# A change to a kernel

A Trainium2 kernel in raw Bass. Each change is traced through the code before it is run; then its result is given, and at the end why.

## The inputs

The reference program's inputs, by name, type and shape:

~~~text
L0_attn_x: float32 [1, 2048, 128]
L0_attn_Wq: float32 [128, 128]
L0_attn_Wk: float32 [128, 128]
L0_attn_Wv: float32 [128, 128]
L0_attn_Wo: float32 [128, 128]
L0_attn_Wf1: float32 [128, 8]
L0_attn_Wf2: float32 [8, 128]
L0_attn_Wg1: float32 [128, 8]
L0_attn_Wg2: float32 [8, 128]
L0_attn_norm_weight: float32 [128]
L0_ffn_gate_w: float32 [8, 128]
L0_ffn_we_gate: float32 [8, 128, 344]
L0_ffn_we_up: float32 [8, 128, 344]
L0_ffn_we_down: float32 [8, 344, 128]
L0_ffn_sw_gate: float32 [128, 344]
L0_ffn_sw_up: float32 [128, 344]
L0_ffn_sw_down: float32 [344, 128]
~~~

## The kernel

This version passes the check below. Parts that the changes do not touch are left out, as marked.

~~~python
from contextlib import ExitStack
import concourse.bass as bass
from concourse import mybir
P = 128
F32 = mybir.dt.float32
F32R = mybir.dt.float32r
I32 = mybir.dt.int32
ALU = mybir.AluOpType
ACT = mybir.ActivationFunctionType
AX_X = mybir.AxisListType.X
CHUNK = 512
TILES = CHUNK // P
EPS = 1e-5
RSQRT_MAGIC = 0x5F3759DF
NEWTON_STEPS = 3
def build(nc, x, Wq, Wk, Wv, Wo, Wf1, Wf2, Wg1, Wg2, norm_weight, gate_w,
          we_gate, we_up, we_down, sw_gate, sw_up, sw_down, out):
    _, TOKENS, E = x.shape
    D = Wf1.shape[1]
    HEADS = E // D
    NE, _, FD = we_gate.shape
    NX = NE + 1
    CHUNKS = TOKENS // CHUNK
    SCALE = float(D) ** -0.5
    ROWS = [(j, min(P, FD - j)) for j in range(0, FD, P)]
    NJ = len(ROWS)
    STEPS = NX * NJ
    LO = 32
    STAGE = 2
    HEAD = 5
    EARLY_AT = {0: [0, 1], 1: [2], 2: [3], 4: [4], 7: [5], 8: [6], 10: [7], 12: [8], 13: [9], 16: [10],
                18: [11], 19: [12], 20: [13]}
    LATE_AT = {1: [14], 2: [15], 3: [16], 5: [17], 6: [18], 8: [19], 9: [20], 11: [21], 12: [22], 15: [23],
               17: [24], 19: [25]}
    END_AT = {STEPS - HEAD + 1: [0], STEPS - HEAD + 2: [1], STEPS - HEAD + 3: [2], STEPS - HEAD + 4: [3]}
    EARLY, LATE = range(0, 14), range(14, 26)
    LATE_STEP = {stage: slot + HEAD for slot, stages in LATE_AT.items() for stage in stages}
    assert E == P and TOKENS % CHUNK == 0 and STEPS % 3 == 0 and NE % 2 == 0
    with ExitStack() as ctx:
        def sb(name, shape, dt=F32):
            return ctx.enter_context(nc.sbuf_tensor(name, shape, dt))
        def bank(name):
            return ctx.enter_context(nc.psum_tensor(name, [P, CHUNK], F32))
        def sem(name):
            return ctx.enter_context(nc.semaphore(name))
        w_out = sb("w_out", [P, E])
        raw_fg1 = sb("raw_fg1", [P, 2, D])
        raw_fg2 = sb("raw_fg2", [D, 2, E])
        raw_route = sb("raw_route", [NE, E])
        norm_w = sb("norm_w", [P, 1])
        raw_gu = sb("raw_gu", [P, STAGE, 2, FD])
        raw_down = sb("raw_down", [P, STAGE, NJ, E])
        proj_hi = sb("proj_hi", [P, 4, E], F32R)
        proj_lo = sb("proj_lo", [P, 4, E], F32R)
        vrep_hi = sb("vrep_hi", [P, D, E], F32R)
        vrep_lo = sb("vrep_lo", [P, D, E], F32R)
        fg1_t = sb("fg1_t", [D, 2, E])
        route_t = sb("route_t", [P, NE])
# ... lines 59 to 63 left out
        head_of = sb("head_of", [P, HEADS])
        head_rows = sb("head_rows", [HEADS, P])
        pick_v = sb("pick_v", [P, D, E], F32R)
        pick_expert = sb("pick_expert", [LO + NE, NE, P], F32R)
        x_res = sb("x_res", [P, TOKENS // P, E])
        stats = sb("stats", [P, TOKENS // P, 6])
        x_mom = sb("x_mom", [P, TOKENS // P, 2])
        x_rs = sb("x_rs", [P, TOKENS // P])
        moments = sb("moments", [P, TILES, 2])
        var_eps = sb("var_eps", [P, TILES * HEADS])
# ... lines 74 to 78 left out
        xn_hi = sb("xn_hi", [P, CHUNK], F32R)
        xn_lo = sb("xn_lo", [P, CHUNK], F32R)
# ... lines 81 to 89 left out
        og = sb("og", [P, CHUNK])
        rs_rows = sb("rs_rows", [HEADS, CHUNK])
        turns = sb("turns", [P, CHUNK])
# ... lines 93 to 110 left out
        h_hi = sb("h_hi", [P, 3, CHUNK], F32R)
        h_lo = sb("h_lo", [P, 3, CHUNK], F32R)
        y_t = sb("y_t", [P, CHUNK])
        y_stats = sb("y_stats", [P, TILES, 6])
        y_mom = sb("y_mom", [P, TILES, 2])
        raw_qkv = y_t[:, 0:3 * E].rearrange("p (w e) -> p w e", w=3)
        pick_expert_f = xs[0:LO + NE].rearrange("p a b -> p (a b)").rearrange("p (e m) -> p e m", e=NE)
        gate_ps = [bank("gate_ps0"), bank("gate_ps1")]
        up_ps = [bank("up_ps0"), bank("up_ps1")]
        y_ps = bank("y_ps")
        w_ps = bank("w_ps")
        a_ps = bank("a_ps")
        o_ps = bank("o_ps")
        a_tok = a_ps[:].rearrange("p (i e) -> p i e", e=E)
        w_tok = w_ps[:].rearrange("p (i e) -> p i e", e=E)
        x_in_landed = [sem(f"x_in_landed{c}") for c in range(CHUNKS)]
        attn_w_landed = sem("attn_w_landed")
        small_w_landed = sem("small_w_landed")
        expert_landed = [sem(f"expert_landed{e}") for e in range(NX)]
        out_stored = sem("out_stored")
        pool_const = sem("pool_const")
        consts_made = sem("consts_made")
        stage_cleared = sem("stage_cleared")
        cw_cleared = sem("cw_cleared")
        keys_made = sem("keys_made")
        small_turned = sem("small_turned")
        small_copied = sem("small_copied")
        fg_composed = sem("fg_composed")
        attn_w_hi = sem("attn_w_hi")
        attn_w_ready = sem("attn_w_ready")
        pick_copied = sem("pick_copied")
# ... lines 142 to 144 left out
        xn_turned = sem("xn_turned")
        xn_hi_made = sem("xn_hi_made")
        xn_lo_made = sem("xn_lo_made")
        qk_projected = sem("qk_projected")
        qk_made = sem("qk_made")
        fg_projected = sem("fg_projected")
        fg_made = sem("fg_made")
        og_made = sem("og_made")
        sq_made = sem("sq_made")
        sq_summed = sem("sq_summed")
# ... lines 155 to 172 left out
        v_spread = sem("v_spread")
        kv_made = sem("kv_made")
        scanned = sem("scanned")
        carried = sem("carried")
        qs_made = sem("qs_made")
# ... lines 178 to 190 left out
        down_done = sem("down_done")
        y_copied = sem("y_copied")
        y_turned = sem("y_turned")
        y_read = sem("y_read")
        x_out_made = sem("x_out_made")
        x_chain = sem("x_chain")
        late_chain = sem("late_chain")
        y_chain = sem("y_chain")
        def atleast(eng, s, value):
            if not (isinstance(value, int) and value <= 0):
                eng.wait_ge(s, value)
        def cols(c):
            return bass.ds(c * CHUNK, CHUNK)
        def ff_cols(c):
            return bass.ds((c % 2) * CHUNK, CHUNK)
        def tile_of(buf, c, i):
            return buf[:, bass.ds(c * TILES + i, 1), :].squeeze(1)
        def tiles(c):
            return bass.ds(c * TILES, TILES)
        def three(out_ap, w_hi, w_lo, v_hi, v_lo, start=True, stop=True):
            nc.tensor.matmul(out_ap, w_hi, v_hi, start=start, stop=False)
            nc.tensor.matmul(out_ap, w_hi, v_lo, start=False, stop=False)
            return nc.tensor.matmul(out_ap, w_lo, v_hi, start=False, stop=stop)
# ... lines 214 to 226 left out
        def program(eng, feed_forward, late, early, end, expert=None, late_counted=None):
            split = 0
            for stage in EARLY:
                early(stage, 0)
                if expert and stage in (1, 3, 11, 12):
                    expert(split)
                    split += 1
            for stage in EARLY:
                if stage + LATE[0] in LATE:
                    late(stage + LATE[0], 0)
                early(stage, 1)
                if expert and stage % 2 == 1 and split < NX:
                    expert(split)
                    split += 1
            if late_counted:
                late_counted()
            for n in range(HEAD):
                feed_forward(n, 0, False)
            with eng.Fori(0, CHUNKS - 2) as c:
                round_of(c, feed_forward, late, early, end)
            round_of(CHUNKS - 2, feed_forward, late, None, end)
            for n in range(HEAD, STEPS):
                feed_forward(n, CHUNKS - 1, False)
            for n in range(2):
                feed_forward(n, CHUNKS, False)
            for stage in range(4):
                end(stage, CHUNKS - 1)
        def spread_bank(c, v):
            return gate_ps[0] if isinstance(c, int) and c < 2 and v % 2 else a_ps
        block = ctx.enter_context(nc.Block())
        @block.sync
        def _(sp):
            def load_expert(n):
                landed = expert_landed[n]
                gate, up, down = ((sw_gate, sw_up, sw_down) if n == 0
                                  else (we_gate[n - 1], we_up[n - 1], we_down[n - 1]))
                s = n % STAGE
                if n >= STAGE:
                    sp.wait_ge(expert_lo, n - STAGE + 1)
                sp.dma_start(raw_gu[:, s, 0, :], gate).then_inc(landed, 16)
                sp.dma_start(raw_gu[:, s, 1, :], up).then_inc(landed, 16)
                if n == 0:
                    sp.wait_ge(stage_cleared, 1)
                whole = FD // P * P
                sp.dma_start(raw_down[:, s, 0:FD // P, :],
                             down[0:whole, :].rearrange("(j p) e -> p j e", p=P)).then_inc(landed, 16)
                sp.dma_start(raw_down[0:FD - whole, s, FD // P, :], down[whole:FD, :]).then_inc(landed, 16)
            x_tok = x[0].rearrange("(i p) e -> p i e", p=P)
            sp.dma_start(x_res[:, 0:TILES, :], x_tok[:, 0:TILES, :]).then_inc(x_in_landed[0], 16)
            for i, w in enumerate((Wq, Wk, Wv)):
                sp.dma_start(raw_qkv[:, i, :], w).then_inc(attn_w_landed, 16)
            load_expert(0)
            for c in range(1, CHUNKS):
                sp.dma_start(x_res[:, c * TILES:(c + 1) * TILES, :],
                             x_tok[:, c * TILES:(c + 1) * TILES, :]).then_inc(x_in_landed[c], 16)
            for n in range(1, NX):
                load_expert(n)
            out_tok = out[0].rearrange("(i p) e -> p i e", p=P)
            with sp.Fori(0, CHUNKS) as c:
                sp.wait_ge(x_out_made, c + 1)
                sp.dma_start(out_tok[:, tiles(c), :], x_res[:, tiles(c), :]).then_inc(out_stored, 16)
            sp.wait_ge(out_stored, 16 * CHUNKS)
        @block.gpsimd
        def _(pool):
# ... lines 291 to 309 left out
            nc.gpsimd.affine_select(out=pick_expert_f, in_=pick_expert_f, compare_op=ALU.not_equal,
                                    fill=1.0, base=-LO, pattern=[[-1, NE], [0, P]],
                                    channel_multiplier=1).then_inc(consts_made, 1)
            nc.gpsimd.memset(raw_down[:], 0.0).then_inc(stage_cleared, 1)
            nc.gpsimd.memset(cw_rows[:].bitcast(F32), 0.0).then_inc(cw_cleared, 1)
            nc.gpsimd.memset(prob[:, :, NE:2 * NE], -1.0)
            nc.gpsimd.memset(keys[:], -1.0).then_inc(keys_made, 1)
            def early(s, c):
                if 5 <= s < 5 + D:
                    v = s - 5
                    pool.wait_ge(scanned, D * c + v + 1)
                    pool.nop(nofuse=True)
                    nc.gpsimd.tensor_copy(carry[:, v:v + 1], state[:, v % 2, CHUNK - 1:CHUNK]).then_inc(carried, 1)
                    pool.wait_ge(qs_hi_made, D * c + v + 1)
                    nc.gpsimd.tensor_tensor(qs_lo[:, v % 2, :], qs[:, v % 2, :], qs_hi[:, v % 2, :].bitcast(F32),
                                            ALU.subtract).then_inc(qs_lo_made, 1)
            def late(s, c):
                pass
            def end(s, c):
                pass
            def feed_forward(n, c, beside):
                if isinstance(c, int) and c == CHUNKS and n == 1:
                    return
                if n >= 1 or not (isinstance(c, int) and c == 0):
                    before = (n - 1) % STEPS
                    pool.wait_ge(h_hi_made, STEPS * c + n)
                    nc.gpsimd.tensor_tensor(h_lo[:, before % 3, :], h[:, before % 2, :],
                                            h_hi[:, before % 3, :].bitcast(F32),
                                            ALU.subtract).then_inc(h_lo_made, 1)
                e, j = divmod(n, NJ)
                if j == 1 and e < NE and not (isinstance(c, int) and c == CHUNKS):
                    pool.wait_ge(xs_hi_made, NE * c + e + 1)
                    nc.gpsimd.tensor_tensor(xs_lo[:, e % 2, :], xs[:, e % 2, :], xs_hi[:, e % 2, :].bitcast(F32),
                                            ALU.subtract).then_inc(xs_lo_made, 1)
            def expert(n):
                pool.wait_ge(expert_hi, n + 1)
                s = n % STAGE
                nc.gpsimd.tensor_tensor(gu_lo[:, n], raw_gu[:, s], gu_hi[:, n].bitcast(F32), ALU.subtract)
                nc.gpsimd.tensor_tensor(down_lo[:, n], raw_down[:, s], down_hi[:, n].bitcast(F32),
                                        ALU.subtract).then_inc(expert_lo, 1)
            program(pool, feed_forward, late, early, end, expert)
        @block.scalar
        def _(act):
            act.dma_start(raw_fg1[:, 0, :], Wf1).then_inc(small_w_landed, 16)
            act.dma_start(raw_fg1[:, 1, :], Wg1).then_inc(small_w_landed, 16)
            act.dma_start(raw_fg2[:, 0, :], Wf2).then_inc(small_w_landed, 16)
            act.dma_start(raw_fg2[:, 1, :], Wg2).then_inc(small_w_landed, 16)
            act.dma_start(raw_route[:], gate_w).then_inc(small_w_landed, 16)
            act.dma_start(norm_w[:], norm_weight.rearrange("(p a) -> p a", a=1)).then_inc(small_w_landed, 16)
            act.dma_start(w_out[:], Wo).then_inc(small_w_landed, 16)
            def copy(dst, src):
                return nc.scalar.activation(dst, src, ACT.Copy)
            def early(s, c):
                if s == 1:
                    act.wait_ge(xn_turned, c + 1)
                    atleast(act, v_spread, D * c)
                    copy(xn_hi[:], a_ps[:]).then_inc(xn_hi_made, 1)
                if s == 2:
                    act.wait_ge(qk_projected, c + 1)
                    atleast(act, qs_made, D * c)
                    nc.scalar.activation(q[:], a_ps[:], ACT.Silu)
                    nc.scalar.activation(k[:], o_ps[:], ACT.Silu).then_inc(qk_made, 1)
                if s == 3:
                    act.wait_ge(fg_projected, c + 1)
                    atleast(act, og_made, c)
                    nc.scalar.activation(f[:], a_ps[:], ACT.Sigmoid)
                    nc.scalar.activation(g[:], o_ps[:], ACT.Sigmoid).then_inc(fg_made, 1)
                if 5 <= s < 5 + D:
                    v = s - 5
                    act.wait_ge(qs_made, D * c + v + 1)
                    atleast(act, qs_summed, D * c + v - 1)
                    copy(qs_hi[:, v % 2, :], qs[:, v % 2, :]).then_inc(qs_hi_made, 1)
            def late(s, c):
                if s == 14:
                    act.wait_ge(og_made, c + 1)
                    atleast(act, logits_made, c)
                    nc.scalar.activation(turns[:], og[:], ACT.Square).then_inc(sq_made, 1)
                if s == 15:
                    act.wait_ge(rs_turned, c + 1)
# ... lines 389 to 404 left out
            def feed_forward(n, c, beside):
# ... lines 406 to 418 left out
                if j == 1 and e < NE:
                    act.wait_ge(xs_made, NE * c + e + 1)
                    atleast(act, up_done, STEPS * c + (NJ * e if e >= 2 else 0))
                    copy(xs_hi[:, e % 2, :], xs[:, e % 2, :]).then_inc(xs_hi_made, 1)
            def end(s, c):
                if s == 0:
                    act.wait_ge(down_done, STEPS * (c + 1))
                    copy(y_t[:], y_ps[:]).then_inc(y_copied, 1)
            def expert(n):
                act.wait_ge(expert_landed[n], 64)
                if n == 0:
                    act.wait_ge(stage_cleared, 1)
                s = n % STAGE
                copy(gu_hi[:, n], raw_gu[:, s])
                copy(down_hi[:, n], raw_down[:, s]).then_inc(expert_hi, 1)
            program(act, feed_forward, late, early, end, expert)
        @block.vector
        def _(dve):
            Y_LINKS = 3 + 1 + 3 * NEWTON_STEPS + 1
            per_chunk = {y_chain: Y_LINKS}
            done = {}
            def link(chain, c, ins):
                done[chain] = done.get(chain, 0) + 1
                ins.then_inc(chain, 1)
                dve.wait_ge(chain, c * per_chunk.get(chain, 0) + done[chain])
            def rsqrt(chain, c, out_ap, n):
                v, y, t, mh = var_eps[:, 0:n], out_ap, newton[:, 0:n], minus_half[:, 0:n]
                nc.vector.tensor_scalar(mh, v, -0.5, None, ALU.mult)
                link(chain, c, nc.vector.tensor_scalar(y.bitcast(I32), v.bitcast(I32), -0.5, float(RSQRT_MAGIC),
                                                       ALU.mult, ALU.add))
                for step in range(NEWTON_STEPS):
                    link(chain, c, nc.vector.tensor_tensor(t, y, y, ALU.mult))
                    link(chain, c, nc.vector.tensor_tensor(t, t, mh, ALU.mult))
                    last = nc.vector.scalar_tensor_tensor(y, t, 1.5, y, ALU.add, ALU.mult)
                    if step < NEWTON_STEPS - 1:
                        link(chain, c, last)
                return last
            def tile_stats(chain, c, src, mom, count=TILES):
                for i in range(count):
                    last = nc.vector.bn_stats(stats[:, i, :], src(i))
                link(chain, c, last)
                dve.nop(nofuse=True)
                for i in range(count):
                    last = nc.vector.bn_aggr(mom[:, i, :], stats[:, i, :])
                link(chain, c, last)
                link(chain, c, nc.vector.tensor_scalar(var_eps[:, 0:count], mom[:, 0:count, 1], EPS, None,
                                                       ALU.add))
            def normalise(dst, src, mean, rstd):
                for i in range(TILES):
                    last = nc.vector.tensor_scalar(dst[:, i, :], src(i), mean(i), rstd(i),
                                                   ALU.subtract, ALU.mult)
                return last
            def mean(i):
                return moments[:, i, 0:1]
            def rstd(i):
                return rs[:, i:i + 1]
            def spread(ap):
                return ap.unsqueeze(2).to_broadcast([P, TILES, NE])
            def early(s, c):
                if s == 0:
                    if isinstance(c, int) and c < 2:
                        at, count = (0, TILES) if c == 0 else (TILES, TOKENS // P - TILES)
                        for landed in x_in_landed[0:1] if c == 0 else x_in_landed[1:]:
                            dve.wait_ge(landed, 16)
                        tile_stats(x_chain, 0, lambda i: x_res[:, at + i, :], x_mom[:, at:at + count, :], count)
                        link(x_chain, 0, rsqrt(x_chain, 0, x_rs[:, at:at + count], count))
                    atleast(dve, xn_turned, c)
                    normalise(xn, lambda i: tile_of(x_res, c, i),
                              lambda i: x_mom[:, bass.ds(c * TILES + i, 1), 0:1].squeeze(1),
                              lambda i: x_rs[:, bass.ds(c * TILES + i, 1)]).then_inc(xn_made, 1)
                if s == 1:
                    dve.wait_ge(xn_hi_made, c + 1)
                    nc.vector.tensor_tensor(xn_lo[:], a_ps[:], xn_hi[:].bitcast(F32),
                                            ALU.subtract).then_inc(xn_lo_made, 1)
                if 4 <= s < 4 + D:
                    v = s - 4
                    if v == 0:
                        dve.wait_ge(qk_made, c + 1)
                        dve.wait_ge(fg_made, c + 1)
                    dve.wait_ge(v_spread, D * c + v + 1)
                    kv = spread_bank(c, v)
                    nc.vector.tensor_tensor(kv[:], kv[:], k[:], ALU.mult).then_inc(kv_made, 1)
                    dve.wait_ge(kv_made, D * c + v + 1)
                    atleast(dve, carried, D * c + v - 1)
                    first_state = 0.0 if isinstance(c, int) and c == 0 else carry[:, v:v + 1]
                    nc.vector.tensor_tensor_scan(state[:, v % 2, :], f[:], kv[:], first_state,
                                                 ALU.mult, ALU.add).then_inc(scanned, 1)
                    dve.wait_ge(scanned, D * c + v + 1)
                    atleast(dve, qs_lo_made, D * c + v - 1)
                    nc.vector.tensor_tensor(qs[:, v % 2, :], state[:, v % 2, :], q[:], ALU.mult).then_inc(qs_made, 1)
                if s == 13:
                    dve.wait_ge(qs_summed, D * c + D)
                    nc.vector.scalar_tensor_tensor(og[:], o_ps[:], SCALE, g[:], ALU.mult,
                                                   ALU.mult).then_inc(og_made, 1)
            def late(s, c):
                def lk(ins):
                    link(late_chain, c, ins)
                if s == 14:
                    dve.wait_ge(sq_summed, c + 1)
                    done[late_chain] = 0
                    lk(nc.vector.tensor_scalar(var_eps[:], w_ps[:, 0:TILES * HEADS], 1.0 / D, EPS,
                                               ALU.mult, ALU.add))
                    rsqrt(late_chain, c, rs[:], TILES * HEADS).then_inc(rs_made, 1)
                if s == 16:
                    dve.wait_ge(rs_spread, c + 1)
                    nc.vector.scalar_tensor_tensor(turns[:], og[:], norm_w[:], w_ps[:], ALU.mult,
                                                   ALU.mult).then_inc(on_made, 1)
                if s == 17:
                    dve.wait_ge(attn_projected, c + 1)
                    tile_stats(late_chain, c, lambda i: w_tok[:, i, :], moments)
                if s == 18:
                    lk(rsqrt(late_chain, c, rs[:, 0:TILES], TILES))
                    normalise(an, lambda i: w_tok[:, i, :], mean, rstd).then_inc(attn_read, 1)
                    dve.wait_ge(attn_read, c + 1)
                    lk(nc.vector.tensor_tensor(x_res[:, tiles(c), :], an[:], x_res[:, tiles(c), :],
# ... lines 534 to 587 left out
            def end(s, c):
                if s == 1:
                    dve.wait_ge(y_turned, c + 1)
                    done[y_chain] = 0
                    tile_stats(y_chain, c, lambda i: a_tok[:, i, :], moments)
                if s == 2:
                    link(y_chain, c, rsqrt(y_chain, c, rs[:, 0:TILES], TILES))
                if s == 3:
                    link(y_chain, c, normalise(an, lambda i: a_tok[:, i, :], mean, rstd))
                    nc.vector.tensor_tensor(x_res[:, tiles(c), :], an[:], x_res[:, tiles(c), :],
                                            ALU.add).then_inc(x_out_made, 1)
            def late_counted():
                per_chunk[late_chain] = done[late_chain]
            dve.wait_ge(attn_w_landed, 48)
            v_cols = raw_qkv[:, 2, :].rearrange("p (h v) -> p v h", v=D).unsqueeze(3).to_broadcast([P, D, HEADS, D])
            vh = vrep_hi[:].rearrange("p v (h k) -> p v h k", k=D)
            vl = vrep_lo[:].rearrange("p v (h k) -> p v h k", k=D)
            nc.vector.tensor_copy(proj_hi[:, 0:2, :], raw_qkv[:, 0:2, :])
            nc.vector.tensor_copy(vh, v_cols).then_inc(attn_w_hi, 1)
            dve.wait_ge(attn_w_hi, 1)
            nc.vector.tensor_tensor(proj_lo[:, 0:2, :], raw_qkv[:, 0:2, :], proj_hi[:, 0:2, :].bitcast(F32),
                                    ALU.subtract)
            nc.vector.tensor_tensor(vl, v_cols, vh.bitcast(F32), ALU.subtract).then_inc(attn_w_ready, 1)
            dve.wait_ge(small_turned, 1)
            nc.vector.tensor_copy(fg1_t[:], a_ps[0:D, 0:2 * E].rearrange("d (g e) -> d g e", g=2))
            nc.vector.tensor_copy(route_t[:], a_ps[:, 2 * E:2 * E + NE]).then_inc(small_copied, 1)
            dve.wait_ge(fg_composed, 1)
            fg = o_ps[:, 0:2 * E].rearrange("p (g e) -> p g e", g=2)
            nc.vector.tensor_copy(proj_hi[:, 2:4, :], fg).then_inc(attn_w_hi, 1)
            dve.wait_ge(attn_w_hi, 2)
            nc.vector.tensor_tensor(proj_lo[:, 2:4, :], fg, proj_hi[:, 2:4, :].bitcast(F32),
                                    ALU.subtract).then_inc(attn_w_ready, 1)
            nc.vector.memset(pick_v[:].bitcast(F32), 0.0).then_inc(pick_copied, 1)
            dve.wait_ge(pick_copied, 1)
            dve.wait_ge(consts_made, 1)
            for v in range(D):
                nc.vector.tensor_copy(pick_v[:, v, :].rearrange("p (h w) -> p h w", w=D)[:, :, v], head_of[:])
            nc.vector.tensor_copy(pick_expert[:], pick_expert_f).then_inc(pick_copied, 1)
            dve.wait_ge(keys_made, 1)
            program(dve, feed_forward, late, early, end, None, late_counted)
        @block.tensor
        def _(pe):
            def turn(dst, src, rows=P):
                return nc.tensor.transpose(dst, src, ident[0:rows, 0:rows])
            def early(s, c):
                if s == 1:
                    pe.wait_ge(xn_made, c + 1)
                    atleast(pe, scanned, D * c)
                    for i in range(TILES):
                        last = turn(a_tok[:, i, :], xn[:, i, :])
                    last.then_inc(xn_turned, 1)
                if s == 2:
                    pe.wait_ge(xn_lo_made, c + 1)
                    if isinstance(c, int):
                        pe.wait_ge(attn_w_ready, 1)
                    three(a_ps[:], proj_hi[:, 0, :], proj_lo[:, 0, :], xn_hi[:], xn_lo[:])
                    atleast(pe, og_made, c)
                    three(o_ps[:], proj_hi[:, 1, :], proj_lo[:, 1, :], xn_hi[:], xn_lo[:]).then_inc(qk_projected, 1)
                if s == 3:
                    if isinstance(c, int):
                        pe.wait_ge(attn_w_ready, 2)
                    pe.wait_ge(qk_made, c + 1)
                    three(a_ps[:], proj_hi[:, 2, :], proj_lo[:, 2, :], xn_hi[:], xn_lo[:])
                    three(o_ps[:], proj_hi[:, 3, :], proj_lo[:, 3, :], xn_hi[:], xn_lo[:]).then_inc(fg_projected, 1)
                if 4 <= s < 4 + D:
                    v = s - 4
                    if v == 0:
                        pe.wait_ge(fg_made, c + 1)
                    ring = 2 if isinstance(c, int) and c < 2 else 1
                    atleast(pe, scanned, D * c + max(v + 1 - ring, 0))
                    three(spread_bank(c, v)[:], vrep_hi[:, v, :], vrep_lo[:, v, :], xn_hi[:],
                          xn_lo[:]).then_inc(v_spread, 1)
                if 6 <= s < 6 + D:
                    v = s - 6
                    if v == 0 and isinstance(c, int):
                        pe.wait_ge(pick_copied, 2)
                    pe.wait_ge(qs_lo_made, D * c + v + 1)
                    nc.tensor.matmul(o_ps[:], pick_v[:, v, :], qs_hi[:, v % 2, :], start=(v == 0), stop=False)
                    nc.tensor.matmul(o_ps[:], pick_v[:, v, :], qs_lo[:, v % 2, :], start=False,
                                     stop=(v == D - 1)).then_inc(qs_summed, 1)
            def late(s, c):
                def xs_read():
                    if not (isinstance(c, int) and c == 0):
                        pe.wait_ge(xs_made, NE * (c - 1) + min(LATE_STEP[s] // NJ + 1, NE))
# ... lines 672 to 722 left out
            def feed_forward(n, c, beside):
# ... lines 724 to 727 left out
                row, r = ROWS[j]
                half = ff_cols(c)
                x_hi, x_lo = ff_hi[:, half], ff_lo[:, half]
                if n == 0:
                    pe.wait_ge(x2_lo_made, c + 1)
                    pe.wait_ge(cw_lo_made, c + 1)
                if j == 0 and isinstance(c, int) and c == 0 or n >= HEAD and j == 0:
                    pe.wait_ge(expert_lo, e + 1)
                if j == 0 and e < NE:
# ... lines 737 to 741 left out
                    nc.tensor.matmul(w_ps[:], pick_expert[:, e, :], cw_rows[:, half],
                                     start=True, stop=True).then_inc(cw_spread, 1)
                atleast(pe, silu_done, STEPS * c + max(n - 1, 0))
                three(gate_ps[n % 2][0:r, :], gu_hi[:, e, 0, row:row + r], gu_lo[:, e, 0, row:row + r],
# ... lines 746 to 758 left out
            def end(s, c):
                if s == 1:
                    pe.wait_ge(y_copied, c + 1)
                    pe.wait_ge(scanned, D * min(c + 3, CHUNKS) if isinstance(c, int) else D * (c + 3))
                    for i in range(TILES):
                        last = turn(a_tok[:, i, :], y_t[:, i * P:(i + 1) * P])
                    last.then_inc(y_turned, 1)
            pe.wait_ge(small_w_landed, 16 * 7)
            pe.wait_ge(consts_made, 1)
            for i in range(2):
                turn(a_ps[0:D, i * E:(i + 1) * E], raw_fg1[:, i, :])
            turn(a_ps[:, 2 * E:2 * E + NE], raw_route[:], NE).then_inc(small_turned, 1)
            pe.wait_ge(small_copied, 1)
            for i in range(2):
                last = nc.tensor.matmul(o_ps[:, i * E:(i + 1) * E], fg1_t[:, i, :], raw_fg2[:, i, :],
                                        start=True, stop=True)
            last.then_inc(fg_composed, 1)
            program(pe, feed_forward, late, early, end)
_INS = ["x", "Wq", "Wk", "Wv", "Wo", "Wf1", "Wf2", "Wg1", "Wg2", "norm_weight"]
_FFN = ["gate_w", "we_gate", "we_up", "we_down", "sw_gate", "sw_up", "sw_down"]
def kernel(**inputs):
# ... lines 780 to 784 left out
    for name in ["L0_attn_" + n for n in _INS] + ["L0_ffn_" + n for n in _FFN]:
        a = np.ascontiguousarray(inputs[name])
        arrays[f"in_{name}"] = a
        args.append(nc.dram_tensor(f"in_{name}", a.shape, mybir.dt.from_np(a.dtype), kind="ExternalInput").ap())
    shape = inputs["L0_attn_x"].shape
    out = nc.dram_tensor("out_0", shape, F32, kind="ExternalOutput").ap()
# ... lines 791 to 794 left out
~~~

## The check

Each version is built for the chip and then run in the instruction-level simulator with its race detector on. The run must end, and the outputs must be finite and agree with the reference within bounds. A version can fail by a data race, a semaphore race, a deadlock, NaN or inf, wrong values, a read of memory that it has not written, or a refusal by the build. The simulator fills memory that was never written with NaN and refuses most reads of bytes that still belong to an earlier tile.

## Change 1, to the kernel above

~~~diff
--- before.py
+++ after.py
@@ -48,6 +48,7 @@
         raw_fg2 = sb("raw_fg2", [D, 2, E])
         raw_route = sb("raw_route", [NE, E])
         norm_w = sb("norm_w", [P, 1])
+        norm_half = sb("norm_half", [P, 1])
         raw_gu = sb("raw_gu", [P, STAGE, 2, FD])
         raw_down = sb("raw_down", [P, STAGE, NJ, E])
         proj_hi = sb("proj_hi", [P, 4, E], F32R)
@@ -111,8 +112,6 @@
         h_hi = sb("h_hi", [P, 3, CHUNK], F32R)
         h_lo = sb("h_lo", [P, 3, CHUNK], F32R)
         y_t = sb("y_t", [P, CHUNK])
-        y_stats = sb("y_stats", [P, TILES, 6])
-        y_mom = sb("y_mom", [P, TILES, 2])
         raw_qkv = y_t[:, 0:3 * E].rearrange("p (w e) -> p w e", w=3)
         pick_expert_f = xs[0:LO + NE].rearrange("p a b -> p (a b)").rearrange("p (e m) -> p e m", e=NE)
         gate_ps = [bank("gate_ps0"), bank("gate_ps1")]
@@ -125,6 +124,7 @@
         w_tok = w_ps[:].rearrange("p (i e) -> p i e", e=E)
         x_in_landed = [sem(f"x_in_landed{c}") for c in range(CHUNKS)]
         attn_w_landed = sem("attn_w_landed")
+        gate_w_landed = sem("gate_w_landed")
         small_w_landed = sem("small_w_landed")
         expert_landed = [sem(f"expert_landed{e}") for e in range(NX)]
         out_stored = sem("out_stored")
@@ -133,8 +133,13 @@
         stage_cleared = sem("stage_cleared")
         cw_cleared = sem("cw_cleared")
         keys_made = sem("keys_made")
-        small_turned = sem("small_turned")
-        small_copied = sem("small_copied")
+        fg1_turned = sem("fg1_turned")
+        fg1_copied = sem("fg1_copied")
+        route_turned = sem("route_turned")
+        route_copied = sem("route_copied")
+        fg_w_hi = sem("fg_w_hi")
+        fg_w_ready = sem("fg_w_ready")
+        pick_cleared = sem("pick_cleared")
         fg_composed = sem("fg_composed")
         attn_w_hi = sem("attn_w_hi")
         attn_w_ready = sem("attn_w_ready")
@@ -145,10 +150,11 @@
         xn_turned = sem("xn_turned")
         xn_hi_made = sem("xn_hi_made")
         xn_lo_made = sem("xn_lo_made")
-        qk_projected = sem("qk_projected")
-        qk_made = sem("qk_made")
-        fg_projected = sem("fg_projected")
-        fg_made = sem("fg_made")
+        kf_projected = sem("kf_projected")
+        kf_made = sem("kf_made")
+        f_made = sem("f_made")
+        qg_projected = sem("qg_projected")
+        qg_made = sem("qg_made")
         og_made = sem("og_made")
         sq_made = sem("sq_made")
         sq_summed = sem("sq_summed")
@@ -191,7 +197,6 @@
         down_done = sem("down_done")
         y_copied = sem("y_copied")
         y_turned = sem("y_turned")
-        y_read = sem("y_read")
         x_out_made = sem("x_out_made")
         x_chain = sem("x_chain")
         late_chain = sem("late_chain")
@@ -199,8 +204,6 @@
         def atleast(eng, s, value):
             if not (isinstance(value, int) and value <= 0):
                 eng.wait_ge(s, value)
-        def cols(c):
-            return bass.ds(c * CHUNK, CHUNK)
         def ff_cols(c):
             return bass.ds((c % 2) * CHUNK, CHUNK)
         def tile_of(buf, c, i):
@@ -228,7 +231,7 @@
             split = 0
             for stage in EARLY:
                 early(stage, 0)
-                if expert and stage in (1, 3, 11, 12):
+                if expert and stage in (0, 1, 3, 13):
                     expert(split)
                     split += 1
             for stage in EARLY:
@@ -251,8 +254,14 @@
                 feed_forward(n, CHUNKS, False)
             for stage in range(4):
                 end(stage, CHUNKS - 1)
+        def roomy(c):
+            return isinstance(c, int) and c < 2
         def spread_bank(c, v):
-            return gate_ps[0] if isinstance(c, int) and c < 2 and v % 2 else a_ps
+            return gate_ps[0] if roomy(c) and v % 2 else a_ps
+        def kf_banks(c):
+            return (gate_ps[1], up_ps[0]) if roomy(c) else (a_ps, o_ps)
+        def qg_banks(c):
+            return (up_ps[1], y_ps) if roomy(c) else (a_ps, o_ps)
         block = ctx.enter_context(nc.Block())
         @block.sync
         def _(sp):
@@ -311,6 +320,7 @@
                                     fill=1.0, base=-LO, pattern=[[-1, NE], [0, P]],
                                     channel_multiplier=1).then_inc(consts_made, 1)
             nc.gpsimd.memset(raw_down[:], 0.0).then_inc(stage_cleared, 1)
+            nc.gpsimd.memset(pick_v[:].bitcast(F32), 0.0).then_inc(pick_cleared, 1)
             nc.gpsimd.memset(cw_rows[:].bitcast(F32), 0.0).then_inc(cw_cleared, 1)
             nc.gpsimd.memset(prob[:, :, NE:2 * NE], -1.0)
             nc.gpsimd.memset(keys[:], -1.0).then_inc(keys_made, 1)
@@ -350,10 +360,10 @@
             program(pool, feed_forward, late, early, end, expert)
         @block.scalar
         def _(act):
-            act.dma_start(raw_fg1[:, 0, :], Wf1).then_inc(small_w_landed, 16)
-            act.dma_start(raw_fg1[:, 1, :], Wg1).then_inc(small_w_landed, 16)
-            act.dma_start(raw_fg2[:, 0, :], Wf2).then_inc(small_w_landed, 16)
-            act.dma_start(raw_fg2[:, 1, :], Wg2).then_inc(small_w_landed, 16)
+            act.dma_start(raw_fg1[:, 0, :], Wf1).then_inc(gate_w_landed, 16)
+            act.dma_start(raw_fg1[:, 1, :], Wg1).then_inc(gate_w_landed, 16)
+            act.dma_start(raw_fg2[:, 0, :], Wf2).then_inc(gate_w_landed, 16)
+            act.dma_start(raw_fg2[:, 1, :], Wg2).then_inc(gate_w_landed, 16)
             act.dma_start(raw_route[:], gate_w).then_inc(small_w_landed, 16)
             act.dma_start(norm_w[:], norm_weight.rearrange("(p a) -> p a", a=1)).then_inc(small_w_landed, 16)
             act.dma_start(w_out[:], Wo).then_inc(small_w_landed, 16)
@@ -365,15 +375,17 @@
                     atleast(act, v_spread, D * c)
                     copy(xn_hi[:], a_ps[:]).then_inc(xn_hi_made, 1)
                 if s == 2:
-                    act.wait_ge(qk_projected, c + 1)
-                    atleast(act, qs_made, D * c)
-                    nc.scalar.activation(q[:], a_ps[:], ACT.Silu)
-                    nc.scalar.activation(k[:], o_ps[:], ACT.Silu).then_inc(qk_made, 1)
+                    act.wait_ge(kf_projected, c + 1)
+                    atleast(act, scanned, D * c)
+                    k_ps, f_ps = kf_banks(c)
+                    nc.scalar.activation(k[:], k_ps[:], ACT.Silu)
+                    nc.scalar.activation(f[:], f_ps[:], ACT.Tanh, scale=0.5).then_inc(kf_made, 1)
                 if s == 3:
-                    act.wait_ge(fg_projected, c + 1)
+                    act.wait_ge(qg_projected, c + 1)
                     atleast(act, og_made, c)
-                    nc.scalar.activation(f[:], a_ps[:], ACT.Sigmoid)
-                    nc.scalar.activation(g[:], o_ps[:], ACT.Sigmoid).then_inc(fg_made, 1)
+                    q_ps, g_ps = qg_banks(c)
+                    nc.scalar.activation(q[:], q_ps[:], ACT.Silu)
+                    nc.scalar.activation(g[:], g_ps[:], ACT.Tanh, scale=0.5).then_inc(qg_made, 1)
                 if 5 <= s < 5 + D:
                     v = s - 5
                     act.wait_ge(qs_made, D * c + v + 1)
@@ -431,9 +443,17 @@
                 s = n % STAGE
                 copy(gu_hi[:, n], raw_gu[:, s])
                 copy(down_hi[:, n], raw_down[:, s]).then_inc(expert_hi, 1)
+            act.wait_ge(attn_w_landed, 48)
+            copy(proj_hi[:, 0:2, :], raw_qkv[:, 0:2, :])
+            copy(vrep_hi[:].rearrange("p v (h k) -> p v h k", k=D),
+                 raw_qkv[:, 2, :].rearrange("p (h v) -> p v h", v=D).unsqueeze(3).to_broadcast([P, D, HEADS, D])
+                 ).then_inc(attn_w_hi, 1)
             program(act, feed_forward, late, early, end, expert)
         @block.vector
         def _(dve):
+            v_cols = raw_qkv[:, 2, :].rearrange("p (h v) -> p v h", v=D).unsqueeze(3).to_broadcast([P, D, HEADS, D])
+            vh = vrep_hi[:].rearrange("p v (h k) -> p v h k", k=D)
+            vl = vrep_lo[:].rearrange("p v (h k) -> p v h k", k=D)
             Y_LINKS = 3 + 1 + 3 * NEWTON_STEPS + 1
             per_chunk = {y_chain: Y_LINKS}
             done = {}
@@ -474,41 +494,60 @@
                 return rs[:, i:i + 1]
             def spread(ap):
                 return ap.unsqueeze(2).to_broadcast([P, TILES, NE])
+            def x_statistics(c, count):
+                at, count = c * TILES, count * TILES
+                for landed in x_in_landed[c:c + count]:
+                    dve.wait_ge(landed, 16)
+                tile_stats(x_chain, 0, lambda i: x_res[:, at + i, :], x_mom[:, at:at + count, :], count)
+                link(x_chain, 0, rsqrt(x_chain, 0, x_rs[:, at:at + count], count))
+            def key_value(c, v):
+                dve.wait_ge(v_spread, D * c + v + 1)
+                kv = spread_bank(c, v)
+                nc.vector.tensor_tensor(kv[:], kv[:], k[:], ALU.mult).then_inc(kv_made, 1)
             def early(s, c):
                 if s == 0:
-                    if isinstance(c, int) and c < 2:
-                        at, count = (0, TILES) if c == 0 else (TILES, TOKENS // P - TILES)
-                        for landed in x_in_landed[0:1] if c == 0 else x_in_landed[1:]:
-                            dve.wait_ge(landed, 16)
-                        tile_stats(x_chain, 0, lambda i: x_res[:, at + i, :], x_mom[:, at:at + count, :], count)
-                        link(x_chain, 0, rsqrt(x_chain, 0, x_rs[:, at:at + count], count))
+                    if isinstance(c, int) and c == 0:
+                        x_statistics(0, 1)
                     atleast(dve, xn_turned, c)
                     normalise(xn, lambda i: tile_of(x_res, c, i),
                               lambda i: x_mom[:, bass.ds(c * TILES + i, 1), 0:1].squeeze(1),
                               lambda i: x_rs[:, bass.ds(c * TILES + i, 1)]).then_inc(xn_made, 1)
+                    if isinstance(c, int) and c == 0:
+                        attention_weights()
                 if s == 1:
                     dve.wait_ge(xn_hi_made, c + 1)
                     nc.vector.tensor_tensor(xn_lo[:], a_ps[:], xn_hi[:].bitcast(F32),
                                             ALU.subtract).then_inc(xn_lo_made, 1)
+                    if isinstance(c, int) and c == 0:
+                        gate_weights()
+                        selectors()
+                if s == 3 and isinstance(c, int) and c == 0:
+                    x_statistics(1, CHUNKS - 1)
                 if 4 <= s < 4 + D:
                     v = s - 4
                     if v == 0:
-                        dve.wait_ge(qk_made, c + 1)
-                        dve.wait_ge(fg_made, c + 1)
-                    dve.wait_ge(v_spread, D * c + v + 1)
+                        dve.wait_ge(kf_made, c + 1)
+                        nc.vector.tensor_scalar(f[:], f[:], 0.5, 0.5, ALU.mult, ALU.add).then_inc(f_made, 1)
+                    if v == 0 or not roomy(c):
+                        key_value(c, v)
+                    if v == 0:
+                        dve.wait_ge(f_made, c + 1)
+                    dve.wait_ge(kv_made, D * c + v + 1)
                     kv = spread_bank(c, v)
-                    nc.vector.tensor_tensor(kv[:], kv[:], k[:], ALU.mult).then_inc(kv_made, 1)
-                    dve.wait_ge(kv_made, D * c + v + 1)
                     atleast(dve, carried, D * c + v - 1)
                     first_state = 0.0 if isinstance(c, int) and c == 0 else carry[:, v:v + 1]
                     nc.vector.tensor_tensor_scan(state[:, v % 2, :], f[:], kv[:], first_state,
                                                  ALU.mult, ALU.add).then_inc(scanned, 1)
+                    if v + 1 < D and roomy(c):
+                        key_value(c, v + 1)
+                    if v == 0:
+                        dve.wait_ge(qg_made, c + 1)
                     dve.wait_ge(scanned, D * c + v + 1)
                     atleast(dve, qs_lo_made, D * c + v - 1)
                     nc.vector.tensor_tensor(qs[:, v % 2, :], state[:, v % 2, :], q[:], ALU.mult).then_inc(qs_made, 1)
                 if s == 13:
                     dve.wait_ge(qs_summed, D * c + D)
-                    nc.vector.scalar_tensor_tensor(og[:], o_ps[:], SCALE, g[:], ALU.mult,
+                    nc.vector.scalar_tensor_tensor(og[:], g[:], 1.0, o_ps[:], ALU.add,
                                                    ALU.mult).then_inc(og_made, 1)
             def late(s, c):
                 def lk(ins):
@@ -516,12 +555,12 @@
                 if s == 14:
                     dve.wait_ge(sq_summed, c + 1)
                     done[late_chain] = 0
-                    lk(nc.vector.tensor_scalar(var_eps[:], w_ps[:, 0:TILES * HEADS], 1.0 / D, EPS,
+                    lk(nc.vector.tensor_scalar(var_eps[:], w_ps[:, 0:TILES * HEADS], (SCALE / 2) ** 2 / D, EPS,
                                                ALU.mult, ALU.add))
                     rsqrt(late_chain, c, rs[:], TILES * HEADS).then_inc(rs_made, 1)
                 if s == 16:
                     dve.wait_ge(rs_spread, c + 1)
-                    nc.vector.scalar_tensor_tensor(turns[:], og[:], norm_w[:], w_ps[:], ALU.mult,
+                    nc.vector.scalar_tensor_tensor(turns[:], og[:], norm_half[:], w_ps[:], ALU.mult,
                                                    ALU.mult).then_inc(on_made, 1)
                 if s == 17:
                     dve.wait_ge(attn_projected, c + 1)
@@ -598,69 +637,94 @@
                                             ALU.add).then_inc(x_out_made, 1)
             def late_counted():
                 per_chunk[late_chain] = done[late_chain]
-            dve.wait_ge(attn_w_landed, 48)
-            v_cols = raw_qkv[:, 2, :].rearrange("p (h v) -> p v h", v=D).unsqueeze(3).to_broadcast([P, D, HEADS, D])
-            vh = vrep_hi[:].rearrange("p v (h k) -> p v h k", k=D)
-            vl = vrep_lo[:].rearrange("p v (h k) -> p v h k", k=D)
-            nc.vector.tensor_copy(proj_hi[:, 0:2, :], raw_qkv[:, 0:2, :])
-            nc.vector.tensor_copy(vh, v_cols).then_inc(attn_w_hi, 1)
-            dve.wait_ge(attn_w_hi, 1)
-            nc.vector.tensor_tensor(proj_lo[:, 0:2, :], raw_qkv[:, 0:2, :], proj_hi[:, 0:2, :].bitcast(F32),
-                                    ALU.subtract)
-            nc.vector.tensor_tensor(vl, v_cols, vh.bitcast(F32), ALU.subtract).then_inc(attn_w_ready, 1)
-            dve.wait_ge(small_turned, 1)
-            nc.vector.tensor_copy(fg1_t[:], a_ps[0:D, 0:2 * E].rearrange("d (g e) -> d g e", g=2))
-            nc.vector.tensor_copy(route_t[:], a_ps[:, 2 * E:2 * E + NE]).then_inc(small_copied, 1)
-            dve.wait_ge(fg_composed, 1)
-            fg = o_ps[:, 0:2 * E].rearrange("p (g e) -> p g e", g=2)
-            nc.vector.tensor_copy(proj_hi[:, 2:4, :], fg).then_inc(attn_w_hi, 1)
-            dve.wait_ge(attn_w_hi, 2)
-            nc.vector.tensor_tensor(proj_lo[:, 2:4, :], fg, proj_hi[:, 2:4, :].bitcast(F32),
-                                    ALU.subtract).then_inc(attn_w_ready, 1)
-            nc.vector.memset(pick_v[:].bitcast(F32), 0.0).then_inc(pick_copied, 1)
-            dve.wait_ge(pick_copied, 1)
-            dve.wait_ge(consts_made, 1)
-            for v in range(D):
-                nc.vector.tensor_copy(pick_v[:, v, :].rearrange("p (h w) -> p h w", w=D)[:, :, v], head_of[:])
-            nc.vector.tensor_copy(pick_expert[:], pick_expert_f).then_inc(pick_copied, 1)
-            dve.wait_ge(keys_made, 1)
+            def attention_weights():
+                dve.wait_ge(attn_w_hi, 1)
+                nc.vector.tensor_tensor(proj_lo[:, 0:2, :], raw_qkv[:, 0:2, :], proj_hi[:, 0:2, :].bitcast(F32),
+                                        ALU.subtract)
+                nc.vector.tensor_tensor(vl, v_cols, vh.bitcast(F32), ALU.subtract).then_inc(attn_w_ready, 1)
+            def gate_weights():
+                dve.wait_ge(fg1_turned, 1)
+                nc.vector.tensor_copy(fg1_t[:], y_ps[0:D, 0:2 * E].rearrange("d (g e) -> d g e", g=2)
+                                      ).then_inc(fg1_copied, 1)
+                dve.wait_ge(fg_composed, 1)
+                fg = o_ps[:, 0:2 * E].rearrange("p (g e) -> p g e", g=2)
+                nc.vector.tensor_copy(proj_hi[:, 2:4, :], fg).then_inc(fg_w_hi, 1)
+                dve.wait_ge(fg_w_hi, 1)
+                nc.vector.tensor_tensor(proj_lo[:, 2:4, :], fg, proj_hi[:, 2:4, :].bitcast(F32),
+                                        ALU.subtract).then_inc(fg_w_ready, 1)
+            def selectors():
+                dve.wait_ge(route_turned, 1)
+                nc.vector.tensor_copy(route_t[:], y_ps[:, 2 * E:2 * E + NE])
+                nc.vector.tensor_scalar(norm_half[:], norm_w[:], SCALE / 2, None, ALU.mult).then_inc(route_copied, 1)
+                dve.wait_ge(consts_made, 1)
+                dve.wait_ge(pick_cleared, 1)
+                for v in range(D):
+                    nc.vector.tensor_copy(pick_v[:, v, :].rearrange("p (h w) -> p h w", w=D)[:, :, v], head_of[:])
+                nc.vector.tensor_copy(pick_expert[:], pick_expert_f).then_inc(pick_copied, 1)
+                dve.wait_ge(route_copied, 1)
+                dve.wait_ge(keys_made, 1)
             program(dve, feed_forward, late, early, end, None, late_counted)
         @block.tensor
         def _(pe):
             def turn(dst, src, rows=P):
                 return nc.tensor.transpose(dst, src, ident[0:rows, 0:rows])
+            def small_weights():
+                pe.wait_ge(gate_w_landed, 16 * 4)
+                for i in range(2):
+                    last = turn(y_ps[0:D, i * E:(i + 1) * E], raw_fg1[:, i, :])
+                last.then_inc(fg1_turned, 1)
+                pe.wait_ge(small_w_landed, 16 * 3)
+                turn(y_ps[:, 2 * E:2 * E + NE], raw_route[:], NE).then_inc(route_turned, 1)
+                pe.wait_ge(fg1_copied, 1)
+                for i in range(2):
+                    last = nc.tensor.matmul(o_ps[:, i * E:(i + 1) * E], fg1_t[:, i, :], raw_fg2[:, i, :],
+                                            start=True, stop=True)
+                last.then_inc(fg_composed, 1)
             def early(s, c):
                 if s == 1:
+                    if isinstance(c, int) and c == 0:
+                        pe.wait_ge(consts_made, 1)
                     pe.wait_ge(xn_made, c + 1)
                     atleast(pe, scanned, D * c)
                     for i in range(TILES):
                         last = turn(a_tok[:, i, :], xn[:, i, :])
                     last.then_inc(xn_turned, 1)
+                    if isinstance(c, int) and c == 0:
+                        small_weights()
                 if s == 2:
                     pe.wait_ge(xn_lo_made, c + 1)
                     if isinstance(c, int):
                         pe.wait_ge(attn_w_ready, 1)
-                    three(a_ps[:], proj_hi[:, 0, :], proj_lo[:, 0, :], xn_hi[:], xn_lo[:])
+                    k_ps, f_ps = kf_banks(c)
+                    if roomy(c):
+                        atleast(pe, kf_made, c)
+                    three(k_ps[:], proj_hi[:, 1, :], proj_lo[:, 1, :], xn_hi[:], xn_lo[:])
+                    if isinstance(c, int):
+                        pe.wait_ge(fg_w_ready, 1)
                     atleast(pe, og_made, c)
-                    three(o_ps[:], proj_hi[:, 1, :], proj_lo[:, 1, :], xn_hi[:], xn_lo[:]).then_inc(qk_projected, 1)
+                    three(f_ps[:], proj_hi[:, 2, :], proj_lo[:, 2, :], xn_hi[:], xn_lo[:]).then_inc(kf_projected, 1)
                 if s == 3:
-                    if isinstance(c, int):
-                        pe.wait_ge(attn_w_ready, 2)
-                    pe.wait_ge(qk_made, c + 1)
-                    three(a_ps[:], proj_hi[:, 2, :], proj_lo[:, 2, :], xn_hi[:], xn_lo[:])
-                    three(o_ps[:], proj_hi[:, 3, :], proj_lo[:, 3, :], xn_hi[:], xn_lo[:]).then_inc(fg_projected, 1)
+                    if roomy(c):
+                        atleast(pe, qg_made, c)
+                    else:
+                        pe.wait_ge(kf_made, c + 1)
+                    q_ps, g_ps = qg_banks(c)
+                    three(q_ps[:], proj_hi[:, 0, :], proj_lo[:, 0, :], xn_hi[:], xn_lo[:])
+                    if isinstance(c, int) and c == 0:
+                        pe.wait_ge(route_copied, 1)
+                    three(g_ps[:], proj_hi[:, 3, :], proj_lo[:, 3, :], xn_hi[:], xn_lo[:]).then_inc(qg_projected, 1)
                 if 4 <= s < 4 + D:
                     v = s - 4
-                    if v == 0:
-                        pe.wait_ge(fg_made, c + 1)
-                    ring = 2 if isinstance(c, int) and c < 2 else 1
+                    if v == 0 and not roomy(c):
+                        pe.wait_ge(qg_made, c + 1)
+                    ring = 2 if roomy(c) else 1
                     atleast(pe, scanned, D * c + max(v + 1 - ring, 0))
                     three(spread_bank(c, v)[:], vrep_hi[:, v, :], vrep_lo[:, v, :], xn_hi[:],
                           xn_lo[:]).then_inc(v_spread, 1)
                 if 6 <= s < 6 + D:
                     v = s - 6
                     if v == 0 and isinstance(c, int):
-                        pe.wait_ge(pick_copied, 2)
+                        pe.wait_ge(pick_copied, 1)
                     pe.wait_ge(qs_lo_made, D * c + v + 1)
                     nc.tensor.matmul(o_ps[:], pick_v[:, v, :], qs_hi[:, v % 2, :], start=(v == 0), stop=False)
                     nc.tensor.matmul(o_ps[:], pick_v[:, v, :], qs_lo[:, v % 2, :], start=False,
@@ -728,6 +792,9 @@
                 row, r = ROWS[j]
                 half = ff_cols(c)
                 x_hi, x_lo = ff_hi[:, half], ff_lo[:, half]
+                if n == 0 and isinstance(c, int) and c == 0:
+                    pe.wait_ge(qg_made, 2)
+                    pe.wait_ge(scanned, 2 * D)
                 if n == 0:
                     pe.wait_ge(x2_lo_made, c + 1)
                     pe.wait_ge(cw_lo_made, c + 1)
@@ -763,16 +830,6 @@
                     for i in range(TILES):
                         last = turn(a_tok[:, i, :], y_t[:, i * P:(i + 1) * P])
                     last.then_inc(y_turned, 1)
-            pe.wait_ge(small_w_landed, 16 * 7)
-            pe.wait_ge(consts_made, 1)
-            for i in range(2):
-                turn(a_ps[0:D, i * E:(i + 1) * E], raw_fg1[:, i, :])
-            turn(a_ps[:, 2 * E:2 * E + NE], raw_route[:], NE).then_inc(small_turned, 1)
-            pe.wait_ge(small_copied, 1)
-            for i in range(2):
-                last = nc.tensor.matmul(o_ps[:, i * E:(i + 1) * E], fg1_t[:, i, :], raw_fg2[:, i, :],
-                                        start=True, stop=True)
-            last.then_inc(fg_composed, 1)
             program(pe, feed_forward, late, early, end)
 _INS = ["x", "Wq", "Wk", "Wv", "Wo", "Wf1", "Wf2", "Wg1", "Wg2", "norm_weight"]
 _FFN = ["gate_w", "we_gate", "we_up", "we_down", "sw_gate", "sw_up", "sw_down"]
~~~

### Trace

1. The hunks in order.
 - Adds `norm_half`; drops `y_stats`, `y_mom`, `y_read` and `cols`.
 - Adds `gate_w_landed` and splits the small-weight semaphores into `fg1_*`, `route_*`, `fg_w_*`, `pick_cleared`.
 - Replaces `qk_*`/`fg_*` with `kf_*`, `f_made`, `qg_*`.
 - Moves expert stages to (0, 1, 3, 13).
 - Adds `roomy`, `kf_banks`, `qg_banks`.
 - Pool clears `pick_v`. ACT splits four DMAs onto `gate_w_landed`, uses Tanh, and makes `proj_hi[:, 0:2]` and `vrep_hi`.
 - DVE gets `x_statistics`, `key_value` lookahead, new `og` and norm scaling; its preamble becomes three functions.
 - PE's preamble becomes `small_weights`, using `y_ps` and `o_ps`; `feed_forward` gains two waits.

2. Arithmetic of the gates. `f = 0.5*tanh(x/2)+0.5` is the sigmoid. `og` is now `(g+1)*o_ps`, that is, the old value times 2/SCALE. The variance uses `(SCALE / 2) ** 2 / D`, and `norm_half = norm_w*SCALE/2` restores the size. `og[:], g[:], 1.0, o_ps[:]` has one PSUM input, which is legal on VectorE. Values agree.

3. `x_statistics`: `at, count = c * TILES, count * TILES` comes before `x_in_landed[c:c + count]`. For c=0 the slice is [0:4], not [0:1]. Does this hang? Those loads sit on SP behind `load_expert(0)`, whose only wait is `stage_cleared`, set by Pool's start-up memset. It only waits longer. For c=1 the slice is [1:...], enough for the other chunks, and `x_rs` is linked before `early(0, 1)` reads it.

4. Weights. ACT waits `attn_w_landed, 48`, copies `proj_hi[:, 0:2]`, then `vrep_hi`, and increments `attn_w_hi` on the second. ScalarE is a strict FIFO in the Trainium skill's TensorE page. DVE waits `attn_w_hi, 1` before subtracting. The broadcast source has a partition dim and three free dims, which fits a 4-D operand. PE waits `attn_w_ready, 1` at stage 2 before any use. `y_t`, which `raw_qkv` aliases, is rewritten only after `down_done`, behind those matmuls.

5. `pick_v`: Pool's memset increments `pick_cleared`; `selectors` waits it and `consts_made`; PE waits `pick_copied, 1` before stage 6. `norm_half` reads `norm_w`: PE's `small_w_landed, 16 * 3` covers route, norm and `w_out`, and DVE follows through `route_turned`. `route_copied, 1` is then waited by DVE and PE.

6. Start-up progress. PE stage 1 needs `xn_made`, sends `xn_turned`, then blocks in `small_weights` on `fg1_copied`. ACT, after `expert(0)`, makes `xn_hi`; DVE makes `xn_lo`, then enters `gate_weights` and copies. PE composes into `o_ps`, DVE sets `fg_w_ready`. Expert 2's load needs `expert_lo` 1, which Pool gives after stage 0. No cycle.

7. Lookahead. At c=0, v=3, with D=8 (14 early stages, last pick at stage 13), DVE after scan 3 waits `v_spread` 5. PE's spread 4 needs `scanned` 3, and PE must first pass pick 1 in stage 7, needing `qs_lo_made` 2. `qs` 1 was made two steps earlier and ACT and Pool wait only on older items. At v=7 there is no lookahead. For v=0, PE reaches spread 1 with no wait on DVE. Progress holds.

8. Bank reuse, roomy chunks. c=1 `gate_ps[1]`/`up_ps[0]` wait `kf_made` 1; `up_ps[1]`/`y_ps` wait `qg_made` 1. `a_ps` in stage 4 waits `scanned` 8, and stage 2 waited `xn_lo_made`. For v=2, `scanned` 9 frees `a_ps`. Before feed-forward, `qg_made, 2` and `scanned, 2 * D` close all four banks and `gate_ps[0]`. Whether `late` touches these banks lies partly in left-out lines; the printed late code uses `w_ps`.

9. Later chunks return to `a_ps`, `o_ps`. Stage 2 waits `og_made, c` before `o_ps`; stage 3 waits `kf_made, c + 1`; stage 4 waits `qg_made, c + 1`. ACT overwrites `k` and `f` after `scanned, D * c`, and `q`, `g` after `og_made, c`, which follows the last `qs`. The body of `round_of` is not printed; `roomy` is false for any register value.

10. Now `small_weights` in `y_ps`. PE transposes fg1 into `y_ps[0:D, 0:256]`, with `last.then_inc(fg1_turned, 1)`. It then waits only `small_w_landed`, a DMA count, and issues `turn(y_ps[:, 2 * E:2 * E + NE], raw_route[:], NE)`. That writes all 128 partitions, so quadrant 0 of the same 2 KiB bank.

11. What does DVE wait for before `tensor_copy(fg1_t[:], y_ps[0:D, 0:2 * E]...)`? `xn_hi_made` descends from `xn_turned`, earlier than both turns; `fg1_turned` precedes the route turn. `route_turned` is waited only later, in `selectors`. Conversely PE's `fg1_copied` wait comes after the route turn. So nothing orders the DVE read of columns 0..255 in partitions 0..7 with the PE write of columns 256 onward in partitions 0..127.

12. Do disjoint bytes save it? The Trainium skill's PSUM page says TensorE writing and VectorE reading one bank × quadrant collide even at disjoint columns, and that semaphores should guard by bank × quadrant. The removed preamble set `small_turned` on the route turn, after every turn, and so had that order. In likely timing ACT's `expert(0)` delays the DVE copy past the route turn, so a check by time or by byte could stay silent; no wait makes it so.

13. The remaining `y_ps` uses close: the route read follows `route_turned`, and `g_ps` writes follow `route_copied`. The `o_ps` compose read ends before `fg_w_ready`, which PE awaits.

14. Weighing: no hang and no wrong arithmetic was found. The one open pair is PE's route transpose against DVE's fg1 copy in `y_ps`, an unordered PSUM bank conflict present on every build, though the overlap in time is only possible. The forecast is a data race, with real doubt about whether the detector counts banks rather than bytes.

Verdict before the run: it fails with a data race (chance of passing: 42 in 100).

### Result

The version failed with a data race.

~~~text
PsumBankConflict: PSUM bank conflict (core 0): DVE READ(y_ps) and the earlier PE WRITE(y_ps) both use PSUM bank 4, partitions 0-31, and nothing orders them: the earlier instruction is PE instruction #7 and engine DVE is only synchronized with PE instructions through #6.
Prior Instruction I-3160 :  PE Matmult wait:S[small_w_landed]>=48 out=[dt.float32@y_ps_set+256:[[512, 128], [1, 8]]] in=[dt.float32@ident_set:[[128, 8], [1, 8]], dt.float32@raw_route_set:[[128, 8], [1, 128]]] start_tensor_calc=True stop_tensor_calc=True is_transpose=True tile_size=(32, 128) tile_position=(0, 0)  update:S[route_turned]++1
Current Instruction I-1541 : DVE TensorCopy wait:S[fg1_turned]>=1 out=[dt.float32@fg1_t_set:[[256, 8], [1, 256]]] in=[dt.float32@y_ps_set:[[512, 8], [1, 256]]]  update:S[fg1_copied]++1
~~~

## Trying a fix

Step 11 found this pair: the PE write is I-3160, the route turn, PE #7 on `y_ps` bank 4; the DVE read is I-1541, which knows PE only through #6. Moving PE's existing `fg1_copied` wait ahead of the route turn orders them.

~~~diff
--- before.py
+++ after.py
@@ -674,7 +674,7 @@
                     last = turn(y_ps[0:D, i * E:(i + 1) * E], raw_fg1[:, i, :])
                 last.then_inc(fg1_turned, 1)
+                pe.wait_ge(fg1_copied, 1)
                 pe.wait_ge(small_w_landed, 16 * 3)
                 turn(y_ps[:, 2 * E:2 * E + NE], raw_route[:], NE).then_inc(route_turned, 1)
-                pe.wait_ge(fg1_copied, 1)
                 for i in range(2):
                     last = nc.tensor.matmul(o_ps[:, i * E:(i + 1) * E], fg1_t[:, i, :], raw_fg2[:, i, :],
~~~

The route turn now follows the completed fg1 copy, and the compose matmuls still follow both. DVE needs only `fg1_turned` for that copy, so no wait cycle arises; its later route read still waits `route_turned`, and `g_ps` still waits `route_copied`. No count or space changes. The remaining risk is a second fault hidden by the first stop, most likely between the newly used banks and left-out `late` lines. Chance of passing: 85 in 100.

The patched version passed the check.

The pass confirms that the reordered wait closes the reported pair and that no other reported fault lay behind it; the patched version was not run on a chip. The patch cures the fault with a real wait. It gives up the overlap of the route turn with DVE's fg1 copy and no other part of the change. A DVE wait for `route_turned` before that copy is another place to mend; no run tested it.

## Why change 1 failed

The rule comes from the message and the Trainium skill's PSUM page: two engines in one bank and quadrant must be ordered, even at disjoint columns. Before the change, `small_turned` on the route turn placed DVE's copies after every start-up turn.

On a chip an overlap in time raises `PSUM_COLLISION` and corrupts the read; how often the two would overlap was not run.

The trace in hindsight. Steps 10 to 12 decided it: they found the exact pair, the partitions, the disjoint columns and the wait that came too late. The result settles the doubt left in steps 12 and 14: the detector counts banks and partitions, not bytes, and reports the pair by missing order whatever the likely timing. Step 8 left uses of the borrowed banks in `late` to unprinted lines, and step 9 left the body of `round_of` there too. The patched version's pass agrees with those steps in the simulator.

To carry over. When one completion signal over several PE writes to a PSUM bank is split, check that each access by another engine is ordered against every PE write to the same bank and quadrant, earlier or later, disjoint columns included.
